# A change to a kernel

A Trainium2 kernel in raw Bass. Each change is traced through the code before it is run; then its result is given, and at the end why.

## The inputs

From the reference program:

~~~python
kernel_name = 'mk_vit_tower_d4_tok_img1024_r4_1d1927'
~~~

The reference program's inputs, by name, type and shape:

~~~text
x: float32 [16, 3, 96, 96]
L0_tok_cls_token: float32 [1, 1, 256]
L0_tok_cls_pos_embedding: float32 [1, 1, 256]
L0_tok_ln1_g: float32 [768]
L0_tok_ln1_b: float32 [768]
L0_tok_W: float32 [768, 256]
L0_tok_bias: float32 [256]
L0_tok_ln2_g: float32 [256]
L0_tok_ln2_b: float32 [256]
L0_attn_Wq: float32 [256, 256]
L0_attn_bq: float32 [256]
L0_attn_Wk: float32 [256, 256]
L0_attn_bk: float32 [256]
L0_attn_Wv: float32 [256, 256]
L0_attn_bv: float32 [256]
L0_attn_Wo: float32 [256, 256]
L0_attn_bo: float32 [256]
L0_attn_Weq: float32 [256, 256]
L0_attn_beq: float32 [256]
L0_attn_Wek: float32 [256, 256]
L0_attn_bek: float32 [256]
L0_attn_amp_w: float32 [16, 256]
L0_attn_amp_b: float32 [16]
L0_attn_ph_w: float32 [16, 256]
L0_attn_ph_b: float32 [16]
L0_attn_mix_w: float32 [16, 16, 16]
L0_attn_mix_b: float32 [16, 16]
L0_attn_ln_g: float32 [256]
L0_attn_ln_b: float32 [256]
L0_ffn_router_weight: float32 [16, 256]
L0_ffn_router_bias: float32 [16]
L0_ffn_gate_up_proj: float32 [16, 256, 512]
L0_ffn_gate_up_bias: float32 [16, 512]
L0_ffn_down_proj: float32 [16, 256, 256]
L0_ffn_down_bias: float32 [16, 256]
L1_attn_wq: float32 [2, 256, 128]
L1_attn_wk: float32 [2, 256, 128]
L1_attn_wv: float32 [2, 256, 128]
L1_attn_wo: float32 [2, 128, 256]
L1_ffn_Wr: float32 [256, 8]
L1_ffn_W1: float32 [8, 256, 352]
L1_ffn_W2: float32 [8, 256, 352]
L1_ffn_W3: float32 [8, 352, 256]
L2_attn_Wq: float32 [256, 256]
L2_attn_bq: float32 [256]
L2_attn_Wk: float32 [256, 256]
L2_attn_bk: float32 [256]
L2_attn_Wv: float32 [256, 256]
L2_attn_bv: float32 [256]
L2_attn_Wo: float32 [256, 256]
L2_attn_bo: float32 [256]
L2_ffn_w_ln1: float32 [256]
L2_ffn_w_ln2: float32 [256]
L2_ffn_W_kvd: float32 [256, 64]
L2_ffn_W_qd: float32 [256, 64]
L2_ffn_W_ku: float32 [64, 128]
L2_ffn_W_qu: float32 [64, 128]
L2_ffn_W_vu: float32 [64, 256]
L2_ffn_W_ropeq: float32 [64, 128]
L2_ffn_W_ropek: float32 [256, 128]
L2_ffn_W_o: float32 [256, 256]
L2_ffn_Wg_s: float32 [256, 256]
L2_ffn_Wu_s: float32 [256, 256]
L2_ffn_Wd_s: float32 [256, 256]
L2_ffn_Wg_r: float32 [7, 256, 256]
L2_ffn_Wu_r: float32 [7, 256, 256]
L2_ffn_Wd_r: float32 [7, 256, 256]
L2_ffn_W_router: float32 [256, 7]
L2_ffn_routing_bias: float32 [7]
L3_attn_in_proj_weight: float32 [768, 256]
L3_attn_in_proj_bias: float32 [768]
L3_attn_out_proj_weight: float32 [256, 256]
L3_attn_out_proj_bias: float32 [256]
L3_ffn_router_w: float32 [8, 256]
L3_ffn_w1: float32 [8, 256, 1024]
L3_ffn_w2: float32 [8, 1024, 256]
~~~

## The kernel

This version passes the check below. Parts that the changes do not touch are left out, as marked.

~~~python
from contextlib import ExitStack
import numpy as np
import concourse.bass as bass
from concourse import mybir
F32 = mybir.dt.float32
F32R = mybir.dt.float32r
U32 = mybir.dt.uint32
ALU = mybir.AluOpType
ACT = mybir.ActivationFunctionType
AX = mybir.AxisListType
P = 128
IMAGES, SEQ, D = 16, 37, 256
# ... lines 13 to 20 left out
KT = D // P
# ... lines 22 to 31 left out
L2_E = 8
# ... lines 33 to 42 left out
WEIGHTS = {
# ... lines 44 to 48 left out
    "mla": [("mla_lat", KT * P), ("mla_q", D), ("mla_qrot", D), ("mla_k_lat", D), ("mla_k", KT * D),
            ("mla_krot", KT * D), ("mla_v", D), ("mla_o", KT * D), ("mla_router", KT * 8)],
    "l3": [(n, KT * D) for n in ("l3_q", "l3_k", "l3_v", "l3_o")] + [("l3_router", KT * L3_E)],
# ... lines 52 to 57 left out
for layer in ("l1", "l3"):
    WEIGHT_AT.update({n: (FIRST_COLS + at, width) for n, (at, width) in offsets(WEIGHTS[layer])[0].items()})
WEIGHT_ROOM = FIRST_COLS + max(offsets(WEIGHTS[layer])[1] for layer in ("l1", "l3"))
COL_AT, COL_COLS = offsets([
    ("ln1_g", PK), ("ln1_b", PK), ("l0_bq", 2), ("l0_bk", 2), ("l0_beq", 2), ("l0_bek", 2), ("l0_bv", 2),
    ("l2_bq", 2), ("l2_bk", 2), ("w_ln1", 2), ("w_ln2", 2), ("l3_bq", 2), ("l3_bk", 2)])
ROW_AT, ROW_COLS = offsets([
    ("cls", D), ("cls_pos", D), ("ln2_g", D), ("ln2_b", D), ("tok_b", D), ("l0_bv", D), ("l0_bo", D),
    ("l0_ln_g", D), ("l0_ln_b", D), ("l0_mixb", 2 * D), ("l0_ampphb", 2 * HEADS), ("l0_rb", L0_E),
    ("l2_bv", D), ("l2_bo", D), ("mla_rb", 8), ("l3_bv", D), ("l3_bo", D)])
# ... lines 68 to 76 left out
def constants():
# ... lines 78 to 103 left out
    c["cos1"] = np.concatenate([np.cos(rad), np.cos(rad)], 1).T.astype(f)
    c["sin1"] = np.concatenate([-np.sin(rad), np.sin(rad)], 1).T.astype(f)
    inv = (f(1.0) / np.power(f(10000.0), np.arange(0, 8, 2, dtype=f) / f(8))).astype(f)
    ang = (j.astype(f)[:, None] * inv[None]).astype(f)
    cos8, sin8 = np.concatenate([np.cos(ang)] * 2, 1), np.concatenate([-np.sin(ang), np.sin(ang)], 1)
    head_cos = np.concatenate([np.ones((SEQ, 8)), cos8], 1)
    head_sin = np.concatenate([np.zeros((SEQ, 8)), sin8], 1)
# ... lines 111 to 115 left out
    pe = np.concatenate([np.sin(xa), np.cos(xa), np.sin(ya), np.cos(ya)], 1).astype(f)
# ... lines 117 to 128 left out
    c["in_halves"] = np.tile(np.concatenate([np.arange(HCH), np.full(2 * HCH - CHUNK, -1), np.arange(HCH, CHUNK)]).astype(f)[None], (P, 1))
# ... lines 130 to 141 left out
    return np.concatenate([c[n].reshape(P, -1) for n in CONST_AT], 1).astype(f)
# ... lines 143 to 145 left out
def ordered(eng, sem, start=0):
# ... lines 147 to 169 left out
def build(nc, a, out):
    with ExitStack() as ctx:
        names = set()
        retired = []
        def sb(name, shape, dt=F32, where=ctx):
            return where.enter_context(nc.sbuf_tensor(name, shape, dt))
        def sem(name, where=None):
            assert name not in names
            names.add(name)
            if where is None:
                return ctx.enter_context(nc.semaphore(name))
            retired.append(nc.alloc_semaphore(name))
            return retired[-1]
# ... lines 183 to 192 left out
        xn = sb("xn", [P, TILES, D])
# ... lines 194 to 196 left out
        def weight(name, k=KT):
            at, width = WEIGHT_AT[name]
            return w_sb[:, at:at + width].rearrange("p (k n) -> p k n", k=k)
# ... lines 200 to 202 left out
        def row(name, n=None):
            at, width = ROW_AT[name]
            return row_sb[:, at:at + (n or width)]
# ... lines 206 to 334 left out
        l0_width, l3_width = 3 * KT * D, 4096
        expert_w = []
        s_w = [sem("expert_w0"), sem("expert_w1")]
        fetched = [0, 0]
        def fetch(sp, name, width, e, u):
            sp.dma_start(expert_w[0][:, u, 0:width], a[name][bass.ds(e, 1), :, :].rearrange("e p n -> p (e n)"))\
                .then_inc(s_w[u], 16)
        def tokens():
            with ExitStack() as st:
# ... lines 344 to 355 left out
                vector, gpsimd, tensor, scalar = norm_parts(h, xn, follow=values_of("l0", value_terms("l0_v")))
                ON_ACT = 4
                tok_w = weight("tok_w", PK)
# ... lines 359 to 369 left out
                with nc.Block() as block:
# ... lines 371 to 414 left out
                    def _(pool):
# ... lines 416 to 431 left out
                        pool.tensor_tensor(row("cls"), row("cls"), row("cls_pos"), ALU.add).then_inc(s_cls, 1)
# ... lines 433 to 490 left out
                    def _(dve):
# ... lines 492 to 494 left out
                        def fix(t):
                            if t == 0:
                                dve.wait_ge(s_cls, 1)
                            link(dve.tensor_scalar(fixed[:, t, :], row("ln2_b"), const("is_patch")[:, t:t + 1], None,
                                                   ALU.mult))
                            dve.scalar_tensor_tensor(out=fixed[:, t, :], in0=row("cls"), scalar=const("is_cls")[:, t:t + 1],
                                                     in1=fixed[:, t, :], op0=ALU.mult, op1=ALU.add).then_inc(s_fix, 1)
                        def first(g):
# ... lines 503 to 512 left out
                            for t in range(t0, t1):
                                signal(dve.scalar_tensor_tensor(out=h[:, t, :], in0=z[t], scalar=mv2[:, t, 0:1],
                                                                in1=row("ln2_g"), op0=ALU.subtract, op1=ALU.mult))
# ... lines 516 to 575 left out
        def attend(tag, placed, later, ctx_fm, q_fm, k_fm, eq_fm=None, ek_fm=None, mask=None, mask_op=None, scale=1.0, then=None):
# ... lines 577 to 584 left out
            with ExitStack() as st:
# ... lines 586 to 606 left out
                with nc.Block() as block:
                    @block.sync
                    def _(sp):
                        place(sp, later)
                        if then is not None:
                            then(sp)
# ... lines 613 to 755 left out
        def project(tag, layer, jobs, v_terms, v_bias=None, v_tm=None, pads=(), between=None, prepare=None, then=None, layers=(), made=True):
# ... lines 757 to 765 left out
            with ExitStack() as st:
# ... lines 767 to 775 left out
                with nc.Block() as block:
# ... lines 777 to 804 left out
                    def _(dve):
# ... lines 806 to 828 left out
                        for i, ((_, _, dst, bias, _, _), half) in enumerate(units):
# ... lines 830 to 846 left out
                            elif slot % 2:
                                dve.wait_ge(s_unit, i + 1)
                                dst, src = dst[:, c0:c0 + HALF], ps[:, slot, 0:HALF]
                                if bias is None:
                                    dve.tensor_copy(dst, src).then_inc(s_free[slot], 1)
                                else:
                                    dve.tensor_scalar(dst, src, bias, None, ALU.add).then_inc(s_free[slot], 1)
                            other_stage("dve", dve, i)
                    @block.scalar
                    def _(act):
                        if not rot:
                            for i, ((_, _, dst, bias, _, _), half) in enumerate(units):
                                slot, c0 = i % slots, half * HALF
                                if slot % 2 == 0:
                                    act.wait_ge(s_unit, i + 1)
                                    act.activation(dst[:, c0:c0 + HALF], ps[:, slot, 0:HALF], ACT.Identity,
                                                   bias=0.0 if bias is None else bias).then_inc(s_free[slot], 1)
# ... lines 864 to 889 left out
                    def _(sp):
# ... lines 891 to 896 left out
                        if then is not None:
                            then(sp)
                        for name in layers:
                            load(sp, name)
        def plain(w_name, dst, bias=None):
            w = weight(w_name)
            return [([(w[:, k, m * P:(m + 1) * P], x_fm[:, k, :]) for k in range(KT)], None, dst[:, m, :],
                     None if bias is None else col(bias, m), None, None) for m in range(KT)]
        def value_terms(w_name):
            return [(weight(w_name)[:, k, :], x_fm[:, k, :]) for k in range(KT)]
        def project_out(tag, ctx_fm, w_name, bias, target, norm_args, affine=None, to=None):
            two = affine is not None or to is not None
            vector, gpsimd, tensor, scalar = norm_parts(*norm_args)
            with ExitStack() as st:
                s_mm, s_add, s_bias, s_var, s_rstd, s_off = (
                    sem(f"{tag}_{n}", st) for n in ("omm", "oadd", "obias", "ovar", "orstd", "ooff"))
                with nc.Block() as block:
                    @block.tensor
                    def _(pe):
                        for t in range(TILES):
                            for k in range(KT):
                                mm = pe.matmul(ps[:, 4 + t // 2, (t % 2) * D:(t % 2 + 1) * D],
                                               ctx_fm[:, k, t * P:(t + 1) * P],
                                               weight(w_name)[:, k, :], start=(k == 0), stop=(k == KT - 1))
# ... lines 921 to 929 left out
                    def _(pool):
                        if bias is not None:
                            for t in range(TILES):
                                pool.tensor_tensor(target[:, t, :], target[:, t, :], bias, ALU.add)\
# ... lines 934 to 943 left out
                    def _(dve):
                        link, signal, wait, count = ordered(dve, s_add)
                        def value(t):
                            if bias is not None:
# ... lines 948 to 978 left out
        def mix_values(st, v_fm, v_tm):
# ... lines 980 to 991 left out
            def tensor(pe, i):
                if i == 3:
                    for t in range(TILES):
                        for k in range(KT):
                            mm = pe.matmul(ps[:, 4, t * 32:(t + 1) * 32], x_fm[:, k, t * P:(t + 1) * P],
                                           weight("l0_ampph")[:, k, :], start=(k == 0), stop=(k == KT - 1))
                    mm.then_inc(s_ap, 1)
                t = i - FIRST
                if 0 <= t < TILES:
                    if t >= 3:
                        pe.wait_ge(s_sup, t - 2)
                    for k in range(KT):
                        mm = pe.matmul(ps[:, 5 + t % 3, k * D:(k + 1) * D], v_fm[:, k, t * P:(t + 1) * P],
                                       weight("l0_mix")[:, k, :], start=True, stop=True)
# ... lines 1006 to 1014 left out
            def vector(dve, i):
                if i == 3:
# ... lines 1017 to 1019 left out
                    link(dve.tensor_tensor(
                        ap_[:, :, :], ps[:, 4, 0:TILES * 32].rearrange("p (t n) -> p t n", t=TILES),
                        spread(row("l0_ampphb"), "p (a n) -> p a n", [P, TILES, 32], a=1), ALU.add))
# ... lines 1023 to 1033 left out
                if 0 <= t < TILES:
# ... lines 1035 to 1039 left out
                    link(dve.tensor_tensor(bank, bank, row("l0_mixb"), ALU.add))
# ... lines 1041 to 1182 left out
                        sp.dma_start(v_bd[q * S:(q + 1) * S, b0:b1, :, q, 0:HD].rearrange("p b k d -> p (b k) d"),
                                     src[:, b0:b1, :, q, :].rearrange("s b k d -> s (b k) d"))\
                            .then_inc(s_placed[part], 16)
            return v_bd, s_clear, s_placed, clear, place, {"dve": clear_piece}, s_clear_v
        def attend_across(placed, ctx_fm, q_fm, k_fm, scale):
            groups, S = L3_GROUPS, IMAGES
            tag = "l3a"
            ON_POOL, AT_FIRST = 3, 2
            v_bd, s_clear, s_placed, _, place, _, s_clear_v = placed
            with ExitStack() as st:
                q_st = sb(f"{tag}_q_st", [P, 2, KT, 4, 32], where=st)
                k_bd = sb(f"{tag}_k_bd", [P, 2, 4, KT, HPT, S], where=st)
                shifted = sb(f"{tag}_shifted", [P, 2, HEADS, S], where=st)
                top = sb(f"{tag}_top", [P, 2, HEADS], where=st)
                probs = sb(f"{tag}_probs", [P, 2, HEADS * S], where=st)
                p_fm = sb(f"{tag}_p_fm", [P, 2, KT, P], where=st)
                recip = sb(f"{tag}_recip", [P, 2, HEADS], where=st)
                ctx_tm = sb(f"{tag}_ctx_tm", [P, 2, HEADS, HD], where=st)
                s_stage, s_kbd, s_kbd_v, s_scores, s_shift, s_probs, s_pt, s_pfm, s_av, s_ctx, \
                    s_ct, s_ctfm, s_soft, s_norm, s_zero = (sem(f"{tag}_{n}", st) for n in (
                        "stage", "kbd", "kbd_v", "scores", "shift", "probs", "pt", "pfm", "av",
                        "ctx", "ct", "ctfm", "soft", "norm", "zero"))
                def positions(fm, g, n=4):
                    cols = fm[:, :, bass.ds(g * 4, TOKENS)]
                    return cols.rearrange("p k (s b) -> p k b s", b=SEQ)[:, :, 0:n, :]
                hm = spread(const("headmask"), "p (a h o) -> p a h o", [P, KT, HPT, S], a=1, o=1)
                def block_diagonal(eng, n, u, c):
                    src = k_fm[:, :, bass.ds(n * 4 + c, TOKENS)]
                    src = src.rearrange("p k (s b) -> p k b s", b=SEQ)[:, :, 0:1, :]
                    return eng.tensor_tensor(k_bd[:, u, c, :, :, :], src.broadcast_to([P, KT, HPT, S]), hm, ALU.mult)
                with nc.Block() as block:
# ... lines 1214 to 1219 stand in the diff
                            if not has(n):
                                return
                            if has(n - 2):
                                pool.wait_ge(s_scores, n - 1)
                            for c in range(AT_FIRST if isinstance(n, int) and n == 0 else ON_POOL):
                                block_diagonal(pool, n, u, c).then_inc(s_kbd, 1)
                        pipeline(pool, groups, 0, step)
                    @block.scalar
                    def _(act):
                        act.preload_act_table(ACT.Exp)
                        act.sem_inc(s_ctfm, 1)
                        def stage(n, u):
                            act.activation(q_st[:, u, :, :, 0:S], positions(q_fm, n), ACT.Copy).then_inc(s_stage, 1)
                        def step(n, u, r, has):
                            if isinstance(n, int) and n == 0:
                                act.wait_ge(s_zero, 2)
                                stage(0, 0)
                            if has(n - 1):
                                act.wait_ge(s_pt, n)
                                act.activation(p_fm[:, 1 - u, :, :].rearrange("p k r -> p (k r)"),
                                               ps[:, 4, 0:KT * P], ACT.Copy).then_inc(s_pfm, 1)
                            if has(n) and has(n + 1):
                                if has(n - 1):
                                    act.wait_ge(s_scores, n)
                                stage(n + 1, 1 - u)
                            if has(n - 2):
                                act.wait_ge(s_ct, n - 1)
                                real = 4 if not isinstance(n, int) or n - 2 < groups - 1 else SEQ - 4 * (groups - 1)
                                src = ps[:, 7, 0:KT * P].rearrange("p (k c s) -> p k c s", k=KT, c=4)
                                act.activation(positions(ctx_fm, n - 2, real), src[:, :, 0:real, 0:S],
                                               ACT.Copy).then_inc(s_ctfm, 1)
# ... lines 1251 to 1365 left out
        def tiled_experts(tag, w_in, E, top, widths, router, bias=None, clipped=False, down_b=None,
                          dense=None, source=None, then=None, after=None):
            NT = (TOKENS * top + E * (P - 1)) // P
            RING, ROWS, YS = 4, 4, 3
            S, first = (0, 0) if dense is None else (TILES, 1)
            source = xn if source is None else source
            MT, H = len(widths), sum(widths)
            bias_at = 2 * KT * H
# ... lines 1374 to 1381 left out
            with ExitStack() as st:
# ... lines 1383 to 1395 left out
                if dense is None:
                    down_w, s_dw, down_ready = sb(f"{tag}_down_w", [P, E, MT * D], where=st), sem(f"{tag}_dw", st), 16
                else:
                    dense_w, s_dense, dense_ready, down_w, s_dw, down_ready, residual, x_scale = dense
# ... lines 1400 to 1448 left out
                vector, gpsimd, tensor, scalar = norm_parts(h, xn, follow=values_of(after, value_terms(f"{after}_v")))
                RW = router.shape[2]
                x_steps = 1 if dense is None else KT
# ... lines 1452 to 1460 left out
                with nc.Block() as block:
                    @block.sync
                    def _(sp):
                        sp.dma_start(x_dram.rearrange("(t p) d -> p t d", p=P), source[:, :, :]).then_inc(s_xd, 16)
                        if dense is None:
# ... lines 1466 to 1483 left out
                        if then is not None:
                            then(sp)
                    @block.gpsimd
                    def _(pool):
# ... lines 1488 to 1502 left out
                        if dense is not None:
# ... lines 1504 to 1525 left out
                    def _(pe):
# ... lines 1527 to 1537 left out
                        def list_rows():
                            pe.wait_ge(s_marks, 1 + top if dense is None else 2)
# ... lines 1540 to 1573 left out
                        if dense is None:
# ... lines 1575 to 1585 left out
                        for n in range(S + NT + 1):
                            r = n - S
                            if n < S:
                                w_n, x_n = dense_w, x_fm[:, :, n * P:(n + 1) * P]
# ... lines 1590 to 1594 left out
                            if r < NT:
                                for which, s_made in ((0, s_gate), (1, s_up)):
# ... lines 1597 to 1601 left out
                                    for m in range(MT):
                                        for k in range(KT):
                                            c = (which * KT + k) * H + m * P
# ... lines 1605 to 1616 left out
                            if n >= 1:
# ... lines 1618 to 1621 left out
                                for m in range(MT):
                                    if e < S:
                                        own = dense_w[:, width + m * D:width + (m + 1) * D]
# ... lines 1625 to 1646 left out
                    def _(act):
                        for i, table in enumerate(("before", "ones")):
                            act.activation(tables[:, i, :], const(table), ACT.Copy).then_inc(s_tables, 1)
                        if dense is not None:
# ... lines 1651 to 1658 left out
                        act.activation(probs[:, :, :], probs[:, :, :], ACT.Exp if dense is None else ACT.Sigmoid)\
                            .then_inc(s_exp, 1)
                        act.preload_act_table(ACT.Silu)
                        def copy_x(n):
# ... lines 1663 to 1665 left out
                            if dense is None:
# ... lines 1667 to 1672 left out
                        if dense is None:
                            copy_x(0)
                        for n in range(S + NT + 1):
# ... lines 1676 to 1678 left out
                            if n < NT and clipped:
# ... lines 1680 to 1685 left out
                                for m in range(MT):
                                    c = bias_at + MT + m
                                    act.activation(up_sb[:, n % 2, m * P:(m + 1) * P], ps[:, 1, m * P:(m + 1) * P],
                                                   ACT.Identity, bias=ring[:, n % RING, c:c + 1]).then_inc(s_upb, 1)
# ... lines 1690 to 1716 left out
                    def _(dve):
                        link, signal, wait, _ = ordered(dve, s_chain)
                        red3 = spread(red[:, :], "p (t o) -> p t o", [P, TILES, E], o=1)
                        score = lg[:, :, :] if dense is None else probs[:, :, :]
# ... lines 1721 to 1723 left out
                        if bias is None:
                            link(dve.tensor_copy(score, logits))
                        else:
                            link(dve.tensor_tensor(score, logits, spread(bias, "p (a e) -> p a e", [P, TILES, E], a=1),
# ... lines 1728 to 1732 left out
                        def shares():
                            if dense is None:
# ... lines 1735 to 1745 left out
                            if dense is not None:
# ... lines 1747 to 1762 left out
                        def hidden_dense(n):
                            if dense is not None:
# ... lines 1765 to 1809 left out
                        if dense is not None:
# ... lines 1811 to 1856 left out
                        if dense is None:
# ... lines 1858 to 1933 left out
        def column_experts(tag, held, w_in, E, top, H, R, gu_by, dn_by, after, ahead=(), bias=None, dense=None, source=None,
# ... lines 1935 to 1939 left out
            S, first = (0, 0) if dense is None else (TILES, 1)
            N = S + NS
            source = xn if source is None else source
            x_steps = 1 if dense is None else KT
            MT = -(-H // P)
            joint = 2 * H <= 512
            GU = 2 * KT * H
# ... lines 1947 to 1951 left out
            with ExitStack() as st:
# ... lines 1953 to 1982 left out
                own_gu = sb(f"{tag}_own_gu", [P, G - 1, 2, GU], where=st)
                own_dn = sb(f"{tag}_own_dn", [P, G - 1, MT * D], where=st)
                xg_tm = row_sb[:, YS * D:(YS + ROWS) * D].rearrange("p (u d) -> p u d", d=D)
                xg_fm = const("pe")[:, 0:2 * KT * P].rearrange("p (u k r) -> p u k r", u=2, k=KT)
                gate_sb = sb(f"{tag}_gate_sb", [P, 2, H], where=st)
                hid = const("pe")[:, 2 * KT * P:2 * (KT + MT) * P].rearrange("p (u r) -> p u r", u=2)
                hid_fm = row_sb[:, (YS + ROWS) * D:(YS + ROWS) * D + 2 * MT * P].rearrange("p (u r) -> p u r", u=2)
                if S:
                    dense_w, s_dense, dense_ready, residual, x_scale = dense
                    y_dense = sb(f"{tag}_y_dense", [P, S, D], where=st)
                    s_fold, s_base = sem(f"{tag}_fold", st), sem(f"{tag}_base", st)
                y_tm = row_sb[:, 0:YS * D].rearrange("p (u d) -> p u d", d=D)
                back = w_all[:, :, :].rearrange("p e n -> p (e n)")[:, 0:top * TILES * D]\
                    .rearrange("p (i t d) -> p i t d", i=top, t=TILES)
                (s_chain, s_raw, s_exp, s_tables, s_zero, s_pad, s_chosen, s_cnt, s_expert, s_in, s_marks,
                 s_hits, s_sums, s_rows, s_to, s_xd) = (
                    sem(f"{tag}_r{n}", st) for n in ("chain", "raw", "exp", "tables", "zero", "pad", "chosen", "cnt",
                                                     "expert", "in", "marks", "hits", "sums", "rows", "to", "xd"))
                s_xt, s_xfm, s_gate, s_up, s_silu, s_hid, s_ht, s_hfm, s_down, s_ytm, s_diag, s_sum = (
                    sem(f"{tag}_{n}", st) for n in ("xt", "xfm", "gate", "up", "silu", "hid", "ht", "hfm", "down", "ytm",
                                                    "diag", "sum"))
                s_gu = [None] + [[sem(f"{tag}_gu{c}_{u}", st) for u in range(2)] for c in range(1, G)]
                s_dn = [None] + [sem(f"{tag}_dn{c}", st) for c in range(1, G)]
                s_x = [sem(f"{tag}_x{u}", st) for u in range(ROWS)]
                s_y = [sem(f"{tag}_y{u}", st) for u in range(YS)]
                s_back = [sem(f"{tag}_back{t}", st) for t in range(TILES)]
                vector, gpsimd, tensor, scalar = norm_parts(h, xn, follow=values_of(after, value_terms(f"{after}_v")))
                real = [P if t < TILES - 1 else LAST for t in range(TILES)]
                pairs = [(i, t) for i in range(top) for t in range(TILES)]
                unit = {"dve": 1, "act": 1, "pool": 1, "sp": 16}
                mine = {who: ([c + 1 for c, w in enumerate(gu_by) if w == who],
# ... lines 2014 to 2023 stand in the diff
                def gate_at(n):
                    return made_at(n, 0)[:, 0:H]
                def up_at(n):
                    return made_at(n, 0)[:, H:] if joint else made_at(n, 1)
                def held_by(eng, n, c):
                    return eng.value_load(tile_e[n * G + c:n * G + c + 1, 0:1], min_val=0, max_val=E - 1)
                def whole(e, c0, c1):
                    return w_all[:, bass.ds(e, 1), c0:c1].rearrange("p e n -> p (e n)")
                def bring_back(eng, tiles):
                    for u in range(YS):
                        eng.wait_ge(s_y[u], 16 * len(range(u, NS, YS)))
                    src = y_rows[NS * P:, :].rearrange("(i t p) d -> p i t d", i=top, p=P)
                    for t in tiles:
                        eng.dma_start(back[0:real[t], :, t, :], src[0:real[t], :, t, :]).then_inc(s_back[t], 16)
                with nc.Block() as block:
                    @block.sync
                    def _(sp):
                        sp.dma_start(x_dram.rearrange("(t p) d -> p t d", p=P), source[:, :, :]).then_inc(s_xd, 16)
                        for name in ahead:
                            load(sp, name)
                        sp.wait_ge(s_expert, 1)
                        for n in range(NS if mine["sp"][0] else 0):
                            if n >= 2:
                                sp.wait_ge(s_up, S + n - 1)
                            for c in mine["sp"][0]:
                                e = held_by(sp, n, c)
                                sp.dma_start(own_gu[:, c - 1, n % 2, :],
                                             a[w_in][bass.ds(e + first, 1), :, 0:GU].rearrange("e p n -> p (e n)"))\
                                    .then_inc(s_gu[c][n % 2], 16)
                        bring_back(sp, range(0, TILES, 2))
                    @block.gpsimd
                    def _(pool):
                        pool.memset((chosen[:, TILES, :] if CE == E else chosen[:, :, :]).bitcast(F32), 0.0).then_inc(s_zero, 1)
                        if MT * P > H:
                            pool.memset(hid[:, :, H:], 0.0).then_inc(s_pad, 1)
# ... lines 2059 to 2089 left out
                    def _(pe):
# ... lines 2091 to 2109 left out
                        def turn(n):
                            pe.wait_ge(s_x[n % ROWS], 16 * (n // ROWS + 1))
                            for k in range(KT):
                                mm = pe.transpose(ps[:, x_bank, (n % 2) * D + k * P:(n % 2) * D + (k + 1) * P],
# ... lines 2114 to 2127 left out
                        for n in range(N + 2):
                            r = n - S
                            if n < N:
                                if r >= 0:
                                    whose.append(held_by(pe, r, 0))
# ... lines 2133 to 2135 left out
                                for which, (_, wide, s_made, s_free) in enumerate(parts):
# ... lines 2137 to 2139 left out
                                    for k in range(KT):
                                        c0 = (which * KT + k) * wide
                                        if r < 0:
                                            mm = pe.matmul(to, x_fm[:, k, n * P:(n + 1) * P], dense_w[:, c0:c0 + wide],
# ... lines 2144 to 2154 left out
                            if 0 <= n - 1 < N:
# ... lines 2156 to 2159 left out
                                elif MT * P > H:
                                    pe.wait_ge(s_pad, 1)
                                for m in range(MT):
                                    mm = pe.transpose(ps[:, h_bank, m * P:(m + 1) * P], hid[:, e % 2, m * P:(m + 1) * P],
# ... lines 2164 to 2167 left out
                            if n >= 2:
# ... lines 2169 to 2175 left out
                                for m in range(MT):
                                    if e < S:
                                        mm = pe.matmul(ps[:, y_bank + e % 2, 0:D], hid_fm[:, e % 2, m * P:(m + 1) * P],
                                                       dense_w[:, GU + m * D:GU + (m + 1) * D],
                                                       start=(m == 0), stop=(m == MT - 1))
                                    for c in range(0 if e < S else G):
                                        mm = pe.matmul(ps[c * R:(c + 1) * R, y_bank + e % 2, 0:D],
# ... lines 2183 to 2203 left out
                    def _(act):
# ... lines 2205 to 2217 left out
                        def copy_x(n):
# ... lines 2219 to 2221 left out
                            src = ps[:, x_bank, (n % 2) * D:(n % 2 + 1) * D]
# ... lines 2223 to 2230 left out
                        for n in range(N + 2):
# ... lines 2232 to 2237 left out
                            if 0 <= n - 1 < N:
# ... lines 2239 to 2242 left out
                                act.activation(hid_fm[:, e % 2, :], ps[:, h_bank, 0:MT * P], ACT.Copy).then_inc(s_hfm, 1)
                            if 0 < r + 1 < NS:
                                copy_x(r + 1)
                            if n >= 2:
                                e = n - 2
                                act.wait_ge(s_down, e + 1)
                                if e < S:
                                    act.activation(y_dense[:, e, :], ps[:, y_bank + e % 2, 0:D], ACT.Copy).then_inc(s_ytm, 1)
                                else:
# ... lines 2252 to 2254 left out
                                    act.activation(y_tm[:, u, :], ps[:, y_bank + e % 2, 0:D], ACT.Copy).then_inc(s_ytm, 1)
# ... lines 2256 to 2270 left out
                    def _(dve):
# ... lines 2272 to 2277 left out
                        if bias is None:
                            link(dve.tensor_copy(score, logits))
                        else:
                            link(dve.tensor_tensor(score, logits, spread(bias, "p (a e) -> p a e", [P, TILES, E], a=1),
# ... lines 2282 to 2285 left out
                        def hidden(n):
# ... lines 2287 to 2290 left out
                            dve.tensor_tensor(hid[:, n % 2, 0:H], up_at(n), gate_sb[:, n % 2, :], ALU.mult).then_inc(s_hid, 1)
# ... lines 2292 to 2359 left out
                        experts = {}
                        def copy_gu(n):
                            for c in mine["dve"][0]:
                                experts[n, c] = held_by(dve, n, c)
                                dve.tensor_copy(own_gu[:, c - 1, n % 2, :], whole(experts[n, c], 0, GU))\
                                    .then_inc(s_gu[c][n % 2], 1)
                        def copy_dn(n):
                            for c in mine["dve"][1]:
                                if n >= 1:
                                    dve.wait_ge(s_down, S + n)
                                whose = experts[n, c] if (n, c) in experts else held_by(dve, n, c)
# ... lines 2371 to 2419 left out
        def chunked_experts():
# ... lines 2421 to 2423 left out
            base = list(fetched)
            width = KT * L3_FF + L3_FF // P * D
            MT = L3_FF // P
# ... lines 2427 to 2431 left out
            with ExitStack() as st:
# ... lines 2433 to 2469 left out
                def w_slot(n):
                    slot, turn = n % RING, n // RING
                    if slot < 2:
                        return expert_w[0][:, slot, :], s_w[slot], (base[slot] + turn + 1) * 16
# ... lines 2474 to 2484 left out
                with nc.Block() as block:
                    @block.sync
                    def _(sp):
# ... lines 2488 to 2490 left out
                        sp.dma_start(x_dram.rearrange("(t p) d -> p t d", p=P), xn[:, :, :]).then_inc(s_xd, 16)
# ... lines 2492 to 2594 left out
                    def _(dve):
# ... lines 2596 to 2599 left out
                        rank = ranks("l3", st, link, signal, dve, lg[:, :, :], E)
# ... lines 2601 to 2690 left out
                    def _(pool):
                        pool.memset(chosen[:, TILES, :].bitcast(F32), 0.0).then_inc(s_zero, 1)
                        pool.wait_ge(s_in, 1)
                        wide = [P, top, TILES, E]
                        whose = spread(const("token_no").rearrange("p (t i) -> p t i", i=2)[:, :, 0],
                                       "p (a t o) -> p a t o", wide, a=1, o=1)
                        which = spread(const("slot_no")[:, 0:top], "p (i a o) -> p i a o", wide, a=1, o=1)
                        marks_5 = marks[:, :, :, :].rearrange("p (i t) c n -> p i t c n", i=top)
                        in_4 = in_chunk[:, :, :].rearrange("p (i t) n -> p i t n", i=top)
                        for c, what in enumerate((whose, which)):
                            pool.tensor_tensor(marks_5[:, :, :, c, :], in_4, what, ALU.mult).then_inc(s_marks, 1)
                        pool.wait_ge(s_xd, 16)
                        def bring(n):
                            for q in range(2):
                                if n == 0:
                                    pool.wait_ge(s_rows, q + 1)
                                pool.indirect_dma_start(
                                    xp_tm[:, n % ROWS, q, :], None, x_dram,
                                    bass.IndirectOffsetOnAxis(ap=rows_u[:, 0, q, n:n + 1], axis=0))\
                                    .then_inc(s_x[n % ROWS], 16)
                        for n in range(ROWS):
                            bring(n)
                        pool.wait_ge(s_to, 2)
                        for n in range(E + 2):
                            if n + ROWS < E:
                                pool.wait_ge(s_xt, n + 1)
                                bring(n + ROWS)
                            if n >= 2:
                                e = n - 2
                                pool.wait_ge(s_ytm, e + 1)
                                for q in range(2):
# ... lines 2722 to 2737 stand in the diff
        tokens()
        with ExitStack() as st:
            q_fm, eq_fm, ek_fm = (sb(f"l0_{n}", [P, KT, Q_COLS], where=st) for n in ("q_fm", "eq_fm", "ek_fm"))
            k_fm = sb("l0_k_fm", [P, KT, PADDED], where=st)
            placed = placed_values("l0a", st)
            with ExitStack() as st2:
                v_fm = sb("l0_v_fm", [P, KT, PADDED], where=st2)
                v_tm = sb("l0_v_tm", [P, TILES, D], where=st2)
                mixing = mix_values(st2, v_fm, v_tm)
                project("l0p", "l0", plain("l0_v", v_fm, "l0_bv") + plain("l0_q", q_fm, "l0_bq")
                        + plain("l0_k", k_fm, "l0_bk") + plain("l0_eq", eq_fm, "l0_beq")
                        + plain("l0_ek", ek_fm, "l0_bek"), value_terms("l0_v"), row("l0_bv"), v_tm,
                        pads=(q_fm[:, :, TOKENS:], eq_fm[:, :, TOKENS:], ek_fm[:, :, TOKENS:], v_fm[:, :, TOKENS:]), between=mixing,
                        prepare=placed[3])
            ctx_fm = sb("l0_ctx_fm", [P, KT, PADDED], where=st)
            attend("l0a", placed, range(HEADS), ctx_fm, q_fm, k_fm, eq_fm, ek_fm, mask=const("decay"), scale=0.25)
            project_out("l0o", ctx_fm, "l0_o", row("l0_bo"), xn, (h, xn, False, None, logits_of(weight("l0_router"))), affine=(row("l0_ln_g"), row("l0_ln_b")))
        at = WEIGHT_AT["l0_down_b"][0]
        tiled_experts("l0e", "l0_experts", L0_E, L0_TOP, (P, P), weight("l0_router"), row("l0_rb"), clipped=True,
                      down_b=w_sb[0:L0_E, at:at + D], after="l1")
        recycle()
        with ExitStack() as st1:
            l1_w = sb("l1_w", [P, L1_E, 2 * KT * L1_HID + L1_PAD // P * D], where=st1)
            s_l1w = sem("l1_w", st1)
            def bring_l1(sp):
                by_image(sp, v_img, 1, (s_vimg,), ((0, IMAGES),))
                sp.dma_start(l1_w[:, :, :], a["l1_experts"].rearrange("e p n -> p e n")).then_inc(s_l1w, 16)
            with ExitStack() as st:
                q_fm, k_fm, ctx_fm = (sb(f"l1_{n}", [P, KT, PADDED], where=st) for n in ("q_fm", "k_fm", "ctx_fm"))
                jobs = []
                for w, dst in (("l1_q", q_fm), ("l1_k", k_fm)):
                    for terms, _, d, _, _, _ in plain(w, dst):
                        jobs.append((terms, "swap", d, None, const("cos1"), const("sin1")))
                v_img, s_vimg = sb("l1_v_img", [P, IMAGES, D], where=st), sem("l1_vimg", st)
                project("l1p", "l1", jobs, value_terms("l1_v"), pads=(q_fm[:, :, TOKENS:], ctx_fm[:, :, TOKENS:]),
                        then=bring_l1)
                attend_wide((v_img, s_vimg), ctx_fm, q_fm, k_fm, 1.0 / P)
                project_out("l1o", ctx_fm, "l1_o", None, h, (h, xn, False, None, logits_of(weight("l1_router"))))
# ... lines 2776 to 2783 stand in the diff
            k_fm, ctx_fm = (sb(f"l2_{n}", [P, KT, PADDED], where=st) for n in ("k_fm", "ctx_fm"))
            placed = placed_values("l2a", st)
            project("l2p", "l2", plain("l2_q", q_fm, "l2_bq") + plain("l2_k", k_fm, "l2_bk"), value_terms("l2_v"),
# ... lines 2787 to 2793 stand in the diff
            q_fm = sb("mla_q_fm", [P, KT, Q_COLS], where=st)
            k_fm, ctx_fm = (sb(f"mla_{n}", [P, KT, PADDED], where=st) for n in ("k_fm", "ctx_fm"))
            placed = placed_values("mlaa", st)
            latents("mlal", lat)
            one = {n: weight(f"mla_{n}", 1)[:, 0, :] for n in ("q", "qrot", "k_lat", "v")}
            jobs = []
            for m in range(KT):
                f = slice(m * P, (m + 1) * P)
                jobs.append(([(one["q"][:, f], lat)], [(one["qrot"][:, f], lat)], q_fm[:, m, :], None,
                             const("cos2"), const("sin2")))
                jobs.append(([(one["k_lat"][:, f], lat)] + [(weight("mla_k")[:, k, f], x_fm[:, k, :]) for k in range(KT)],
                             [(weight("mla_krot")[:, k, f], x_fm[:, k, :]) for k in range(KT)], k_fm[:, m, :], None,
                             const("cos2"), const("sin2")))
            project("mlap", "mla", jobs, [(one["v"], lat)], pads=(q_fm[:, :, TOKENS:],), prepare=placed[3], made=False,
# ... lines 2808 to 2819 stand in the diff
            placed = placed_across(st)
            project("l3p", "l3", plain("l3_q", q_fm, "l3_bq") + plain("l3_k", k_fm, "l3_bk"), value_terms("l3_v"),
# ... lines 2822 to 2827 stand in the diff
    w = np.asarray(w)
    return np.ascontiguousarray(w.reshape(-1, P, w.shape[1]).transpose(1, 0, 2)).reshape(P, -1)
def by_quads(w):
    w = np.asarray(w)
    return w.reshape(*w.shape[:-1], 2, 2, 4 * HD).swapaxes(-3, -2).reshape(w.shape)
def under(w, above=0, total=P):
    out = np.zeros((total, w.shape[1]), w.dtype)
    out[above:above + w.shape[0]] = w
    return out
def layout(i):
    z = np.float32
    x = np.asarray(i["x"]).reshape(IMAGES, CHANNELS, GRID, PATCH, GRID, PATCH).transpose(0, 2, 4, 3, 5, 1)
    patches = np.zeros((PADDED, PATCH_DIM), z)
    for b in range(IMAGES):
        patches[b * SEQ + 1:(b + 1) * SEQ] = x[b].reshape(GRID * GRID, PATCH_DIM)
    w = {"tok_w": rows_of(i["L0_tok_W"])}
    for n, k in (("q", "Wq"), ("k", "Wk"), ("v", "Wv"), ("eq", "Weq"), ("ek", "Wek"), ("o", "Wo")):
        m = i[f"L0_attn_{k}"].T
        w[f"l0_{n}"] = rows_of(m if n in ("v", "o") else by_quads(m))
    mix = np.zeros((D, 2, P), z)
    for hd in range(HEADS):
        m = i["L0_attn_mix_w"][hd].T
        c = (hd % HPT) * HD
        mix[hd * HD:(hd + 1) * HD, 0, c:c + HD] = m
        mix[hd * HD:(hd + 1) * HD, 1, c:c + HD] = np.roll(m, 1, axis=1)
    w["l0_mix"] = rows_of(mix.reshape(D, 2 * P))
    w["l0_ampph"] = rows_of(np.concatenate([i["L0_attn_amp_w"].T, i["L0_attn_ph_w"].T], 1))
    w["l0_router"] = rows_of(i["L0_ffn_router_weight"].T)
    w["l0_down_b"] = under(i["L0_ffn_down_bias"])
    for n, k in (("q", "wq"), ("k", "wk"), ("v", "wv")):
        m = i[f"L1_attn_{k}"]
# ... lines 2859 to 2864 left out
    w["mla_lat"] = rows_of(np.concatenate([i["L2_ffn_W_qd"], i["L2_ffn_W_kvd"]], 1))
    half_swap = np.concatenate([np.arange(4, 8), np.arange(4)])
# ... lines 2867 to 2882 left out
    w["mla_router"] = rows_of(np.concatenate([i["L2_ffn_W_router"], np.zeros((D, 1), z)], 1))
# ... lines 2884 to 2889 left out
    weights = np.concatenate([w[n] for n in WEIGHT_FROM], 1)
# ... lines 2891 to 2894 left out
        c[f"l0_{n}"] = cols(by_quads(i[f"L0_attn_{n}"]))
    c["l0_bv"] = cols(i["L0_attn_bv"])
    for n in ("bq", "bk"):
        c[f"l2_{n}"] = cols(by_quads(i[f"L2_attn_{n}"]))
    c["w_ln1"], c["w_ln2"] = cols(i["L2_ffn_w_ln1"]), cols(i["L2_ffn_w_ln2"])
    c["l3_bq"], c["l3_bk"] = cols(ipb[:, 0].reshape(-1)), cols(ipb[:, 1].reshape(-1))
    mb = i["L0_attn_mix_b"]
    mixb = np.stack([mb.reshape(2, P), np.roll(mb, 1, axis=1).reshape(2, P)], 1)
    r = {"cls": i["L0_tok_cls_token"], "cls_pos": i["L0_tok_cls_pos_embedding"], "tok_b": i["L0_tok_bias"],
         "ln2_g": i["L0_tok_ln2_g"], "ln2_b": i["L0_tok_ln2_b"], "l0_bv": i["L0_attn_bv"],
         "l0_bo": i["L0_attn_bo"], "l0_ln_g": i["L0_attn_ln_g"], "l0_ln_b": i["L0_attn_ln_b"], "l0_mixb": mixb,
         "l0_ampphb": np.concatenate([i["L0_attn_amp_b"], i["L0_attn_ph_b"]]), "l0_rb": i["L0_ffn_router_bias"],
         "l2_bv": i["L2_attn_bv"], "l2_bo": i["L2_attn_bo"],
         "mla_rb": np.concatenate([i["L2_ffn_routing_bias"], np.zeros(1, z)]), "l3_bv": ipb[:, 2],
         "l3_bo": i["L3_attn_out_proj_bias"]}
    def experts(*parts):
        return np.ascontiguousarray(np.concatenate(
            [p.reshape(p.shape[0], -1, P, p.shape[2]).transpose(0, 2, 1, 3).reshape(p.shape[0], P, -1)
             for p in parts], 2))
    gu = i["L0_ffn_gate_up_proj"]
    pad_in = ((0, 0), (0, L1_PAD - L1_HID), (0, 0))
    def with_shared(shared, routed):
        return np.concatenate([i[f"L2_ffn_{shared}"][None], i[f"L2_ffn_{routed}"]], 0)
    return {
        "patches": tiled(patches), "weights": weights,
        "patches_fm": patches.reshape(TILES, P, PK, P).transpose(3, 0, 2, 1).reshape(P, -1),
        "cols": np.concatenate([c[n] for n in COL_AT], 1),
        "rows": np.concatenate([np.asarray(r[n]).reshape(1, -1) for n in ROW_AT], 1),
        "consts": constants(),
        "l0_experts": np.concatenate([
            experts(gu[:, :, :D], gu[:, :, D:]),
# ... lines 2926 to 2932 stand in the diff
    import concourse.bacc as bacc
    from concourse.bass_utils import run_bass_kernel_spmd
    nc = bacc.Bacc("TRN2", target_bir_lowering=False, num_devices=1)
    arrays, aps = {}, {}
    for name, v in layout({k: np.asarray(v) for k, v in inputs.items()}).items():
        arrays[f"in_{name}"] = np.ascontiguousarray(v)
        aps[name] = nc.dram_tensor(f"in_{name}", v.shape, mybir.dt.from_np(v.dtype), kind="ExternalInput").ap()
    out = nc.dram_tensor("out_dram", (TOKENS, D), F32, kind="ExternalOutput").ap()
    build(nc, aps, out)
    r = run_bass_kernel_spmd(nc, [arrays], core_ids=[0])
    return r.results[0]["out_dram"].reshape(IMAGES, SEQ, D)
~~~

## The check

Each version is built for the chip and then run in the instruction-level simulator with its race detector on. The run must end, and the outputs must be finite and agree with the reference within bounds. A version can fail by a data race, a semaphore race, a deadlock, NaN or inf, wrong values, a read of memory that it has not written, or a refusal by the build. The simulator fills memory that was never written with NaN and refuses most reads of bytes that still belong to an earlier tile.

## Change 1, to the kernel above

~~~diff
--- before.py
+++ after.py
@@ -1214,6 +1214,7 @@
                     @block.sync
                     def _(sp):
                         place(sp, (1, 2))
+                        fetch_l3(sp)
                     @block.gpsimd
                     def _(pool):
                         def step(n, u, r, has):
@@ -2014,10 +2015,10 @@
                               [c + 1 for c, w in enumerate(dn_by) if w == who]) for who in unit}
                 if joint:
                     parts = [(0, 2 * H, s_up, s_hid)]
-                    x_bank, h_bank, y_bank, steps_k = 2, 3, 4, 2 * H
+                    x_bank, h_bank, y_bank = 2, 3, 4
                 else:
                     parts = [(0, H, s_gate, s_silu), (1, H, s_up, s_hid)]
-                    x_bank, h_bank, y_bank, steps_k = 4, 5, 6, H
+                    x_bank, h_bank, y_bank = 4, 5, 6
                 s_gated = parts[0][2]
                 def made_at(n, which):
                     return ps[:, len(parts) * (n % 2) + which, 0:parts[which][1]]
@@ -2722,16 +2723,8 @@
                                     pool.indirect_dma_start(
                                         y_dram, bass.IndirectOffsetOnAxis(ap=rows_u[:, 1, q, e:e + 1], axis=0),
                                         y_tm[:, e % 2, q, :], None).then_inc(s_y[e % 2], 16)
-        down_at, down_width = 2 * KT * D, KT * D
-        dense_w, down_l2 = [], []
         def hold_expert_w():
             expert_w.append(sb("expert_w", [P, 2, 4096]))
-            dense_w.append(expert_w[0][:, 0, 0:l0_width])
-            down_l2.append(expert_w[0][:, 1, 0:(L2_E - 1) * down_width].rearrange("p (e n) -> p e n", n=down_width))
-        def fetch_l2(sp):
-            sp.dma_start(dense_w[0], a["l2_experts"][0, :, :]).then_inc(s_w[0], 16)
-            sp.dma_start(down_l2[0], a["l2_experts"][1:, :, down_at:l0_width].rearrange("e p n -> p e n"))\
-                .then_inc(s_w[1], 16)
         def fetch_l3(sp):
             for u in range(2):
                 fetch(sp, "l3_experts", l3_width, u, u)
@@ -2776,8 +2769,10 @@
             column_experts("l1e", (l1_w, s_l1w, 16), "l1_experts", L1_E, 2, L1_HID, 32, ('dve', 'dve', 'sp'), ('dve', 'dve', 'act'), after="l2",
                            ahead=("l2", "mla"), diag_in=w_sb[:, FIRST_COLS:])
         recycle()
-        hold_expert_w()
         st0 = ExitStack()
+        l2_w, s_l2w = sb("l2_w", [P, L2_E, 3 * KT * D], where=st0), sem("l2_w", st0)
+        def bring_l2(sp):
+            sp.dma_start(l2_w[:, :, :], a["l2_experts"].rearrange("e p n -> p e n")).then_inc(s_l2w, 16)
         x0n = sb("mla_x0n", [P, TILES, D], where=st0)
         with ExitStack() as st:
             q_fm = sb("l2_q_fm", [P, KT, Q_COLS], where=st)
@@ -2787,7 +2782,7 @@
                     row("l2_bv"), pads=(q_fm[:, :, TOKENS:],), prepare=placed[3],
                     then=lambda sp: placed[4](sp, range(6)), layers=("l3",))
             attend("l2a", placed, range(6, HEADS), ctx_fm, q_fm, k_fm, mask=const("sparse"), mask_op=ALU.mult, scale=0.25,
-                   then=fetch_l2)
+                   then=bring_l2)
             project_out("l2o", ctx_fm, "l2_o", row("l2_bo"), h, (xn, x0n, True, "w_ln1", latents_of(weight("mla_lat"))), to=xn)
         with ExitStack() as st:
             lat = sb("mla_lat_fm", [P, PADDED], where=st)
@@ -2808,12 +2803,12 @@
                     then=lambda sp: placed[4](sp, range(HPT)))
             attend("mlaa", placed, range(HPT, HEADS), ctx_fm, q_fm, k_fm, mask=const("causal"), mask_op=ALU.add, scale=0.25)
             project_out("mlao", ctx_fm, "mla_o", None, xn, (xn, x0n, True, "w_ln2", logits_of(weight("mla_router"))))
-        tiled_experts("l2e", "l2_experts", L2_E - 1, 2, (P, P), weight("mla_router"), row("mla_rb", L2_E - 1),
-                      dense=(dense_w[0], s_w[0], 16, down_l2[0], s_w[1], 16, xn, "w_ln2"), source=x0n, then=fetch_l3, after="l3")
-        fetched[0] += 1
-        fetched[1] += 1
+        column_experts("l2e", (l2_w[:, 1:, :], s_l2w, 16), "l2_experts", L2_E - 1, 2, D, 32, ("dve", "dve", "sp"),
+                       ("dve", "dve", "act"), after="l3", bias=row("mla_rb", L2_E - 1),
+                       dense=(l2_w[:, 0, :], s_l2w, 16, xn, "w_ln2"), source=x0n)
         st0.close()
         recycle()
+        hold_expert_w()
         with ExitStack() as st:
             q_fm = sb("l3_q_fm", [P, KT, Q_COLS], where=st)
             k_fm, ctx_fm = (sb(f"l3_{n}", [P, KT, PADDED], where=st) for n in ("k_fm", "ctx_fm"))
@@ -2822,6 +2817,8 @@
                     row("l3_bv"), pads=(q_fm[:, :, TOKENS:], k_fm[:, :, TOKENS:], ctx_fm[:, :, TOKENS:]),
                     prepare=placed[3], then=lambda sp: placed[4](sp, (0,)), between=placed[5])
             attend_across(placed, ctx_fm, q_fm, k_fm, 0.25)
+            fetched[0] += 1
+            fetched[1] += 1
             project_out("l3o", ctx_fm, "l3_o", row("l3_bo"), h, (h, xn, False, None, logits_of(weight("l3_router"))))
         chunked_experts()
 def rows_of(w):
@@ -2926,7 +2923,8 @@
             i["L0_ffn_gate_up_bias"].reshape(L0_E, L0_BIASES, P).transpose(0, 2, 1),
             experts(i["L0_ffn_down_proj"])], 2),
         "l1_experts": experts(i["L1_ffn_W2"], i["L1_ffn_W1"], np.pad(i["L1_ffn_W3"], pad_in)),
-        "l2_experts": experts(with_shared("Wg_s", "Wg_r"), with_shared("Wu_s", "Wu_r"), with_shared("Wd_s", "Wd_r")),
+        "l2_experts": experts(np.concatenate([with_shared("Wg_s", "Wg_r"), with_shared("Wu_s", "Wu_r")], 2),
+                              with_shared("Wd_s", "Wd_r")),
         "l3_experts": experts(i["L3_ffn_w1"], i["L3_ffn_w2"]),
     }
 def kernel(**inputs):
~~~

### Trace

1. The diff, hunk by hunk.
 a. `attend_across`: the sync block now runs `fetch_l3(sp)` after `place(sp, (1, 2))`. It touches `expert_w` slots 0 and 1 and semaphores `s_w[0]`, `s_w[1]`.
 b. `column_experts`: `steps_k` is dropped and the banks are unchanged.
 c. `dense_w`, `down_l2` and `fetch_l2` are removed, and `hold_expert_w` only allocates.
 d. `l2_w` `[P, L2_E, 3*KT*D]`, semaphore `l2_w` and `bring_l2` are added. `hold_expert_w()` leaves this place.
 e. `attend("l2a")` takes `then=bring_l2`.
 f. The L2 experts become `column_experts("l2e", ...)` with `dense`. The `fetched` increments leave this place, and `hold_expert_w()` comes after `st0.close()` and `recycle()`.
 g. After `attend_across`, `fetched[0] += 1` and `fetched[1] += 1` appear.
 h. The host layout of `l2_experts` joins gate and up on axis 2.

2. Host layout against the kernel. Each of the 8 experts gives `[256, 512]` for gate and up, so `experts` yields KT * 512 = 1024 columns, and down yields 2 * 256 = 512. The total is 1536 = 3*KT*D, which is the width of `l2_w`. In `column_experts`, H = 256, so `joint = 2 * H <= 512` is 512 <= 512, true, and `parts = [(0, 2 * H, s_up, s_hid)]`. The address `c0 = (which * KT + k) * wide` is 0 for k=0 and 512 for k=1, each holding gate in the first 256 and up in the next 256. `gate_at` takes `[:, 0:H]` and `up_at` takes `[:, H:]`. GU = 1024, and the down block `GU + m * D` runs to 1536. Layout and indices agree.

3. PSUM banks in the joint form. `made_at(n, which)` gives bank n % 2, 0:512, which is 512 fp32 or exactly one 2 KiB bank. `x_bank` 2, `h_bank` 3 and `y_bank + e % 2` = 4, 5 are disjoint from 0 and 1. Could ScalarE on the gate half collide with VectorE on the up half? The multiply reads `gate_sb`, which ScalarE makes from that bank, so that read depends on the gate read of the same n. The wait itself is in left-out lines. The bank that holds `logits` is also left out, so nothing is decided about it.

4. Buffers borrowed inside the L2 call. MT = 2. `hid` takes `const("pe")` columns 512 to 1024. For L1, the host pads W3 to L1_PAD, a multiple of 128 above L1_HID, and keeps W2 and W1 apart, which fits the non-joint form and so H above 256 and MT at least 3. The L2 use of `pe` and of `hid_fm` is thus no larger than L1's. Does `hid_fm` reach `row("mla_rb")`? Counting ROW_AT, nine rows of 256 give 2304, `l0_mixb` brings 2816, and the amplitude bias, `l0_rb`, `l2_bv` and `l2_bo` follow, so `mla_rb` starts beyond 3328. `hid_fm` ends at (YS + ROWS) * 256 + 512. YS and ROWS are not printed here, but L1 already took at least 768 after the same start with `l2_bv` still live. That leaves `mla_rb`, `l3_bv` and `l3_bo` beyond it.

5. `back` over `w_all`. It uses 2 * 5 * 256 = 2560 columns of 7 * 1536 = 10752, starting at routed expert 0, which lies outside `l2_w[:, 0, :]`. `bring_back` first waits `16 * len(range(u, NS, YS))` on every `s_y[u]`, hence after all outputs are written. The held expert weights are no longer needed then.

6. `own_gu` refill on SP. For n = 2 it waits `s_up >= S + 1`, which is 6 with S = 5 dense tiles. That covers five dense and routed tile 0, whose slot 0 is refilled. For n = 3 it waits 7, covering tile 1. The slot reuse is ordered.

7. Who writes `l2_w`? `bring_l2` issues one DMA, adding 16 to `s_l2w`. Both the `held` tuple and the `dense` tuple name 16 as ready. Semaphore `l2_w` is a new name, so the assertion in `sem` holds on what is printed. `l2_w` occupies 8 * 1536 * 4 = 49152 bytes per partition, against 32768 for the old `expert_w`. The surrounding totals cannot be formed from the printed lines.

8. `expert_w` lifetime. It is allocated after `st0.close()` and `recycle()`. Its first write is `fetch_l3` inside `attend_across`, and its first reader is `chunked_experts`. Nothing printed reads it earlier, and the removed `fetch_l2` goes with the removed reader `tiled_experts("l2e")`.

9. The counts on `s_w`. These are created by `sem("expert_w0")` and `sem("expert_w1")` with `where` None, so they are not put into `retired` and keep their counts. In the passing code, `fetch_l2` adds 16 to each, and `fetch_l3` inside `tiled_experts` adds 16 more, giving 32. `fetched` is raised once, for the L2 load, and `fetch` itself never touches it. `chunked_experts` takes `base = list(fetched)` = [1, 1], and `w_slot(0)` gives slot 0, turn 0, threshold `(base[slot] + turn + 1) * 16` = 32. That agrees with 32.

10. The same after the change. `fetch_l2` is gone, so the only DMA on `s_w[0]` before `chunked_experts` is `fetch(sp, "l3_experts", l3_width, 0, 0)`, and on `s_w[1]` the one with u = 1. Each count becomes 16. The two lines after `attend_across` still raise `fetched` to [1, 1]. `base` is therefore [1, 1], and expert 0 waits for 32 on `s_w[0]`, expert 1 for 32 on `s_w[1]`.

11. Can anything supply the missing 16? Another increment of `s_w[0]` would be a refill of slot 0 for turn 1, expert RING. Such a refill overwrites expert 0's weights, so it must follow their use, and their use is behind the wait for 32. The refill lines are left out. If they issued early, 32 in the passing code would not have guarded turn 0's data either. A `fetched` of 0 at this point would give 16 and match. The added increments are exactly what spoil it.

12. Is the new fetch placed so that it could fall twice? `@block.sync` in `attend_across` runs its body once, and that function is called once. `fetch_l3` loops u = 0, 1, one DMA each. The count stays at 16 per semaphore.

13. Weighing. The layout, the joint banks, the borrowed rows and the `own_gu` ring hold as far as printed. Left-out lines of the dense branch leave some room for an earlier fault, and so does the 16 KiB extra during L2 attention, but neither shows one. The certain fault on every schedule is the threshold of 32 against a count of 16 at the first L3 expert. The forecast is a hang in `chunked_experts`, with the tensor engine waiting on `s_w[0]` and the refill waiting on the tensor engine.

Verdict before the run: it deadlocks (chance of passing: 4 in 100).

### Result

The version deadlocked.

~~~text
DeadlockException: Deadlock detected!
simulate(): machine quiescent with 18 timeline(s) still parked — deadlock:
  core 0 I-13033: parked on SemWait { wait: SyncWait { sync_type: semaphore, id: 184, ant_name: Some("l3c_down"), wait_mode: sem_ge_imm, wait_value: Some(2), wait_reg: None }, receive_overhead_ns: 0 }
  core 0 I-13129: parked on SemWait { wait: SyncWait { sync_type: semaphore, id: 117, ant_name: Some("expert_w0"), wait_mode: sem_ge_imm, wait_value: Some(32), wait_reg: None }, receive_overhead_ns: 12 }
  core 0 I-13615: parked on SemWait { wait: SyncWait { sync_type: semaphore, id: 182, ant_name: Some("l3c_up"), wait_mode: sem_ge_imm, wait_value: Some(1), wait_reg: None }, receive_overhead_ns: 8 }
  core 0 I-13767: parked on SemWait { wait: SyncWait { sync_type: semaphore, id: 180, ant_name: Some("l3c_xt"), wait_mode: sem_ge_imm, wait_value: Some(2), wait_reg: None }, receive_overhead_ns: 7 }
[cut]
~~~

## Trying a fix

Step 10 found it: I-13129 is parked on expert_w0 for 32, which slot 0 can never supply because fetch_l3 brings only 16. The l3c_down, l3c_up and l3c_xt waits look like followers; the message is cut. Dropping both fetched increments restores 16, for expert_w1 too.

~~~diff
--- before.py
+++ after.py
@@ -2818,6 +2818,4 @@
                     prepare=placed[3], then=lambda sp: placed[4](sp, (0,)), between=placed[5])
             attend_across(placed, ctx_fm, q_fm, k_fm, 0.25)
-            fetched[0] += 1
-            fetched[1] += 1
             project_out("l3o", ctx_fm, "l3_o", row("l3_bo"), h, (h, xn, False, None, logits_of(weight("l3_router"))))
         chunked_experts()
~~~

With `fetched` at [0, 0], `w_slot` asks 16 of each of the first two slots, exactly what `fetch_l3` adds, and each later turn asks 16 more. No allocation or instruction is added. The run passed through the L2 experts before it stopped, so their waits are satisfiable. Wrong values, hidden so far by the deadlock, remain possible in the new dense branch, as does a left-out use of `fetched`; both seem unlikely. Chance of passing: 90 in 100.

The patched version passed the check.

The run confirms that two lines left the counter too high and that the L2 expert form, the later `hold_expert_w()` and the new place of `fetch_l3` pass together in the simulator; the patched version was not run on a chip. No run tested any of these hunks alone. The patch cures the fault and gives up nothing of the change but the two increments. No printed line raises `fetched` any more.

## Why change 1 failed

On a semaphore that keeps its count and that only loads raise, a threshold formed from a host-side counter may ask for no more than the loads issued on that semaphore supply, and to guard one load it must also count every earlier load on it. The rule is the code's own arithmetic. Before the change each increment of `fetched` stood for the DMA of `fetch_l2`, so the two moved together. The `turn + 1` in `w_slot` already counts the load by `fetch_l3`, so `fetched` may count only the loads before it, and after the change there are none. A chip would hang too, because the wait can never be met; the Trainium skill's page "Debugging Trainium Hangs" lists unsatisfiable semaphore waits as a cause (not run).

The trace in hindsight. Steps 9 and 10 decided it, and step 12 rightly rules out a second fetch. Step 4 is right that "`mla_rb` starts beyond 3328": `l0_mixb` ends at 2816, then come 32 for `l0_ampphb`, `L0_E`, and 512 for the two L2 rows, so the start is 3360 + `L0_E`. Step 4's reach of `hid_fm` rested on unprinted YS and ROWS, step 3's gate order and step 11's refill on left-out lines. The pass of the patched version settles the doubts about banks and borrowed rows for the simulator only.

To carry over. When a change removes or moves a load that increments a semaphore outliving its phase, recount the DMAs issued on it that the next wait is meant to cover and compare their increments with the whole threshold, here `(base[slot] + turn + 1) * 16`, and not with the counter `fetched` alone.
